# A change to a kernel

A Trainium2 kernel in raw Bass. Each change is traced through the code before it is run; then its result is given, and at the end why.

## The inputs

From the reference program:

~~~python
kernel_name = 'mk_cond_seq_d2_seqx_r4_d025d2'
~~~

The reference program's inputs, by name, type and shape:

~~~text
x: float32 [32, 256, 256]
itok_B_34_63: int32 [32]
fside_Bx16xSxS_0: float32 [32, 16, 256, 256]
condB_safetyscore: float32 [32]
mask_Bx1xSxS_bk0: bool [32, 1, 256, 256]
L0_cond_W_ada: float32 [256, 512]
L0_cond_b_ada: float32 [512]
L0_cond_Wq: float32 [256, 256]
L0_cond_bq: float32 [256]
L0_cond_Wk: float32 [256, 256]
L0_cond_bk: float32 [256]
L0_cond_Wv: float32 [256, 256]
L0_cond_bv: float32 [256]
L0_cond_Wo: float32 [256, 256]
L0_cond_bo: float32 [256]
L0_cond_W1: float32 [256, 1024]
L0_cond_b1: float32 [1024]
L0_cond_W2: float32 [1024, 256]
L0_cond_b2: float32 [256]
L0_cond_g2: float32 [256]
L0_cond_beta2: float32 [256]
L1_cond_U: float32 [256, 32]
L1_cond_V: float32 [256, 32]
L1_cond_safety_bias: float32 [256]
L1_cond_gate_w1: float32 [64, 256]
L1_cond_gate_b1: float32 [64]
L1_cond_gate_w2: float32 [1, 64]
L1_cond_gate_b2: float32 [1]
L1_cond_resp_w: float32 [256, 32]
L1_cond_resp_b: float32 [256]
~~~

## The kernel

This version passes the check below. Parts that the changes do not touch are left out, as marked.

~~~python
from contextlib import ExitStack
import numpy as np
import concourse.bass as bass
from concourse import mybir
F32 = mybir.dt.float32
F32R = mybir.dt.float32r
BF16 = mybir.dt.bfloat16
I32 = mybir.dt.int32
U8 = mybir.dt.uint8
ALU = mybir.AluOpType
ACT = mybir.ActivationFunctionType
P = 128
B, S, D = 32, 256, 256
H, HD = 16, 16
F = 1024
R = 32
GW = 64
QT = S // P
DC = D // P
FC = F // P
HG = 4
NG = H // HG
# ... lines 23 to 36 left out
HI_LO = [(0, 0), (0, 1), (1, 0)]
# ... lines 38 to 40 left out
def f32(a):
    return a.bitcast(F32)
class Batch:
    def __init__(self, off, i=None):
# ... lines 45 to 47 left out
        self.off, self.i = off, i
    def plus(self, k):
        return Batch(self.off + k, self.i)
# ... lines 51 to 58 left out
        for off in range(2):
# ... lines 60 to 62 left out
def attention_block_kernel(nc, x, itok, fside, score, mask, W_ada, b_ada, Wq, bq, Wk, bk, Wv, bv, Wo, bo,
                           W1, b1, W2, b2, g2, beta2, U, V, safety_bias, gate_w1T, gate_b1, gate_w2T, gate_b2,
                           resp_wT, resp_b, freqs, out):
    with ExitStack() as ctx:
        def sb(name, shape, dt=F32):
            return ctx.enter_context(nc.sbuf_tensor(name, shape, dt))
        def sem(name):
            return ctx.enter_context(nc.semaphore(name))
        x2_d = nc.dram_tensor("x2_d", (B, S, D), F32, kind="Internal").ap()
        wq = sb("wq", [P, DC, D]); wqp = sb("wqp", [P, DC, D]); wkp = sb("wkp", [P, DC, D]); wk = sb("wk", [P, DC, D]); wv = sb("wv", [P, DC, D]); wo = sb("wo", [P, DC, D])
        w1 = sb("w1", [P, DC, F]); w2 = sb("w2", [P, FC, D]); wada = sb("wada", [P, 2, 2 * D])
        bqk = sb("bqk", [P, 2, DC]); bqr = sb("bqr", [P, 2, DC]); perm = sb("perm", [P, P]); half = sb("half", [P, 2]); bqm = sb("bqm", [P, 2, DC]); bada = sb("bada", [P, 2 * DC]); b1c = sb("b1c", [P, FC]); b1t = sb("b1t", [P, FC])
        g2c = sb("g2c", [P, DC]); be2c = sb("be2c", [P, DC])
        bvb = sb("bvb", [P, D]); bob = sb("bob", [P, D]); b2b = sb("b2b", [P, D]); cb = sb("cb", [P, D]); cb2 = sb("cb2", [P, D])
        ident = sb("ident", [P, P]); later = sb("later", [P, R, R]); expo = sb("expo", [P, 2, 2])
        frq = sb("frq", [P, 1]); tti = sb("tti", [P, B], I32); ttf = sb("ttf", [P, B]); ang = sb("ang", [P, B])
        turns = sb("turns", [P, 2, B]); red = sb("red", [P, 2, B]); red2 = sb("red2", [P, 2, B])
        sc = sb("sc", [P, 2, B]); sct = sb("sct", [P, 2, B]); emb = sb("emb", [P, 2, B])
        adaS = sb("adaS", [P, DC, B]); adaB = sb("adaB", [P, DC, B])
        scr = sb("scr", [P, B]); modh = sb("modh", [P, B]); modt = sb("modt", [P, B])
# ... lines 83 to 89 stand in the diff
        work = sb("work", [P, 8192])
        qm = work[:, 0:2048].rearrange("p (b a c s) -> p b a c s", b=2, a=2, c=DC)
        kT = work[:, 2048:3072].rearrange("p (b c s) -> p b c s", b=2, c=DC)
        xt = sb("xt", [P, 2, QT, D])
        xt_at = nc.sbuf_base - 4 * 2 * QT * D
        st6 = sb("st6", [P, QT, 6]); mv = sb("mv", [P, QT, 2])
        vpe = sb("vpe", [P, QT]); rstd = sb("rstd", [P, QT]); mneg = sb("mneg", [P, QT]); nmr = sb("nmr", [P, QT])
        xn = sb("xn", [P, QT, D]); xT = sb("xT", [P, DC, S]); xres = sb("xres", [P, 2, QT, D])
        xres_at = nc.sbuf_base - 4 * 2 * QT * D
        vt = sb("vt", [P, 2, QT, H, VW])
        vt_at = nc.sbuf_base - 4 * 2 * QT * H * VW
        mk = sb("mk", [P, 2, QT, S], U8); maskv = sb("maskv", [P, QT, S])
        nmax = sb("nmax", [P, 2, H, QT])
        pv_sb = sb("pv_sb", [P, 2, NG, S]); rec = sb("rec", [P, QT, H]); ctxn = sb("ctxn", [P, QT, D]); ctxT = sb("ctxT", [P, DC, S]); x2s = sb("x2s", [P, 2, QT, D])
        def lay(name, shape, at):
            return nc.alloc_sbuf_tensor_at(name, shape, F32R, offset=at)[:]
        w1s = [lay("w1_high", [P, DC, F], ring_at), lay("w1_rest", [P, DC, F], ring_at + 4 * DC * F)]
        w2s_at = ring_at + 4 * 2 * DC * F
        w2s = [lay("w2_high", [P, FC, D], w2s_at), lay("w2_rest", [P, FC, D], w2s_at + 4 * FC * D)]
        gTs_at = w2s_at + 4 * 2 * FC * D
# ... lines 110 to 116 stand in the diff
            n = int(np.prod(shape))
            i = 0 if place[0] + n <= regions[0].shape[1] else 1
            a = regions[i][:, place[i]:place[i] + n]
            place[i] += n
            if len(shape) == 2:
                return a.rearrange("p (a b) -> p a b", a=shape[0])
            return a.rearrange("p (a b c) -> p a b c", a=shape[0], b=shape[1])
        y2 = carve(2, QT, D)
        yb = carve(2, QT, D)
        yn = carve(QT, D)
        hT = carve(DC, S)
        th = carve(4, 2, S)
        up = carve(4, 2, S)
        gT = carve(FC, S)
        hid = carve(2, QT, D)
        hidT = carve(DC, S)
        rsp = carve(QT, D)
        fin = carve(2, QT, D)
        pooled = sb("pooled", [P, DC]); h1 = sb("h1", [P, GW]); h1w = sb("h1w", [P, GW]); zsum = sb("zsum", [P, 1]); gth = sb("gth", [P, 1]); strg = sb("strg", [P, 2])
        st6b = sb("st6b", [P, QT, 6]); mvb = sb("mvb", [P, 2, QT, 2]); vpeb = sb("vpeb", [P, QT]); rstdb = sb("rstdb", [P, QT]); mnegb = sb("mnegb", [P, QT]); nmrb = sb("nmrb", [P, QT])
        bank = [ctx.enter_context(nc.psum_tensor(f"bank{i}", [P, 512], F32)) for i in range(8)]
        def tiles2(i):
            return bank[i][:].rearrange("p (a s) -> p a s", a=2)
        score_ps = [tiles2(r) for r in range(HG)]
# ... lines 141 to 146 stand in the diff
        s_gcol = sem("s_gcol"); s_gram = sem("s_gram"); s_gii = sem("s_gii"); s_gnrm = sem("s_gnrm"); s_gp = sem("s_gp"); s_grec = sem("s_grec"); s_gcoef = sem("s_gcoef"); s_gprod = sem("s_gprod"); s_gupd = sem("s_gupd"); s_gself = sem("s_gself")
        s_rm = sem("s_rm"); s_rmc = sem("s_rmc")
        s_x = [sem("s_x0"), sem("s_x1")]; s_mk = [sem("s_mk0"), sem("s_mk1")]; s_bias = [sem(f"s_bias{i}") for i in range(RING)]
        s_x2st = [sem("s_x2st0"), sem("s_x2st1")]
        s_maskv = sem("s_maskv"); s_masked = sem("s_masked"); s_pool = sem("s_pool"); s_rstd = sem("s_rstd")
        s_stats6 = sem("s_stats6"); s_stats = sem("s_stats"); s_reduced = sem("s_reduced"); s_ptd = sem("s_ptd"); s_xT = sem("s_xT")
        s_qev = sem("s_qev"); s_kev = sem("s_kev"); s_v = sem("s_v"); s_xres = sem("s_xres"); s_rec = sem("s_rec"); s_ctxn = sem("s_ctxn"); s_x2 = sem("s_x2")
        s_xn = sem("s_xn"); s_exp = sem("s_exp"); s_pta = sem("s_pta"); s_pvc = sem("s_pvc"); s_ctxT = sem("s_ctxT")
        s_qk = sem("s_qk"); s_tp = sem("s_tp"); s_pv = sem("s_pv"); s_xtp = sem("s_xtp"); s_qp = sem("s_qp"); s_kp = sem("s_kp"); s_vp = sem("s_vp"); s_xb = sem("s_xb")
# ... lines 156 to 162 stand in the diff
            return w.rearrange("(c p) n -> p c n", p=P)
        def load_x01(sp, i):
            sp.dma_start(xt[:, i], x[i].rearrange("(t p) d -> p t d", p=P)).then_inc(s_x[i], 16)
        loads_t = [(tti[:], itok.partition_broadcast(P)), (frq[:], freqs.rearrange("(p a) -> p a", a=1)), (scr[:], score.partition_broadcast(P))]
        loads_ada = [(wada[:], columns(W_ada)), (bada[:], b_ada)]
        loads_att = [(wv[:], columns(Wv)), (bvb[:], bv.partition_broadcast(P)), (bob[:], bo.partition_broadcast(P)), (wo[:], columns(Wo)),
                     (uv[:, 0], columns(U)), (uv[:, 1], columns(V))]
        loads_rest = [(dst, src, s_load) for dst, src in [
            (w1[:], W1.rearrange("(c p) n -> p c n", p=P)), (w2[:], W2.rearrange("(c p) n -> p c n", p=P)),
# ... lines 172 to 175 left out
            (respT[:], resp_wT),
# ... lines 177 to 181 left out
        def free_pT(eng, b, h):
            g = h // HG
# ... lines 184 to 187 left out
        def _(sp):
# ... lines 189 to 195 left out
            for t, src in enumerate((bq, bk)):
# ... lines 197 to 259 left out
        def _(pool):
            nc.gpsimd.memset(ident[:], 0.0)
# ... lines 262 to 265 left out
            nc.gpsimd.affine_select(out=ident[:], in_=ident[:], compare_op=ALU.not_equal, fill=1.0, base=0,
                                    pattern=[[-1, P]], channel_multiplier=1)
            nc.gpsimd.affine_select(out=later[:], in_=later[:], compare_op=ALU.is_gt, fill=0.0, base=0,
                                    pattern=[[-1, R], [1, R]], channel_multiplier=0).then_inc(s_const, 1)
# ... lines 270 to 277 left out
            def gs_update(i):
# ... lines 279 to 285 left out
                nc.gpsimd.tensor_tensor(uv[:], uv[:], gprod[:], ALU.add).then_inc(s_gupd, 1)
# ... lines 287 to 312 left out
            def add_mask(b, g):
                slot, h0 = 2 * b.par + g // 2, (g % 2) * HG
                if g % 2 == 0:
                    pool.wait_ge(s_bias[slot], 32 * b.half + 32)
                for qt in range(QT):
                    v = ring[:, slot, qt, h0:h0 + HG]
                    m = maskv[:, qt:qt + 1].to_broadcast([P, HG, S])
# ... lines 320 to 322 left out
            def body(b, n):
                main = n is None or n < B
                step = n is None or n >= 1
# ... lines 326 to 333 left out
                if step:
# ... lines 335 to 338 left out
                if step:
# ... lines 340 to 354 left out
            def add_b2(b):
# ... lines 356 to 358 left out
                nc.gpsimd.tensor_tensor(yb[:, b.par], y2[:, b.par], b2b[:].unsqueeze(1).to_broadcast([P, QT, D]), ALU.add).then_inc(s2_yb, 1)
# ... lines 360 to 366 left out
        def _(dve):
# ... lines 368 to 393 left out
            link(nc.vector.scalar_tensor_tensor(red[:], turns[:], -C1, ang[:].unsqueeze(1).to_broadcast([P, 2, B]), ALU.mult, ALU.add))
# ... lines 395 to 401 left out
            for a in range(2):
                ins = nc.vector.tensor_copy(perm[:].rearrange("p (r a d) -> p a r d", r=HG, a=2)[:, a], ident[:].rearrange("p (d a r) -> p a r d", d=HD, a=2)[:, a])
# ... lines 404 to 406 left out
            for r in range(HG):
                nc.vector.memset(half[32 * r:32 * r + HD, 0:1], 1.0)
                link(nc.vector.memset(half[32 * r:32 * r + HD, 1:2], 0.0))
            def heads_in_rows(w, rows):
                split = w[:].rearrange("p c (n d a r) -> p (c n) a r d", n=DC, d=HD, a=2)
                return split, rows[:].rearrange("p c (n r a d) -> p (c n) a r d", n=DC, d=HD, a=2)
# ... lines 413 to 421 left out
            perm_ps = bank[6][:, 0:2 * DC].rearrange("p (t c) -> p t c", t=2)
# ... lines 423 to 433 left out
            for c in range(DC):
                nc.vector.tensor_scalar(adaS[:, c], bank[5][:, c * B:(c + 1) * B], bada[:, c:c + 1], 1.0, ALU.add, ALU.add)
            for c in range(DC):
                link(nc.vector.tensor_scalar(adaB[:, c], bank[5][:, (DC + c) * B:(DC + c + 1) * B], bada[:, DC + c:DC + c + 1], None, ALU.add))
            def gs_products(b):
                i = b.n
                dve.wait_ge(s_gram, i + 1)
                if b.i is not None or b.off >= 1:
                    dve.wait_ge(s_gcoef, i)
                nc.vector.tensor_copy(gii[:], gs_ps[:, :, bass.ds(i, 1)].rearrange("p a r -> p (a r)"))
                ahead = later[:, bass.ds(i, 1)].to_broadcast([P, 2, R])
                nc.vector.scalar_tensor_tensor(gsb[:], gs_ps, -1.0, ahead, ALU.mult, ALU.mult).then_inc(s_gii, 1)
# ... lines 446 to 461 stand in the diff
                    dve.wait_ge(s_qk, NG * b.n + h // HG + 1)
                for qt in range(QT):
                    v = ring[:, slot, qt, h % CH]
                    if h % HG == 0:
                        dve.wait_ge(s_masked, 2 * NG * b.n + 2 * (h // HG) + qt + 1)
                    dve.nop(nofuse=True)
                    nc.vector.tensor_tensor_reduce(out=v, in0=score_ps[h % HG][:, qt], in1=v, scale=-1.0, scalar=ROW_MAX_NEG,
                                                   op0=ALU.add, op1=ALU.min, accum_out=nmax[:, b.par, h, qt:qt + 1]).then_inc(s_reduced, 1)
            def copy_pT(b, h):
                dve.wait_ge(s_tp, H * b.n + h + 1)
                free_pT(dve, b, h)
                nc.vector.tensor_copy(pT[:, h % (2 * HG)], tp_ps[h % 2]).then_inc(s_ptd, 1)
# ... lines 474 to 478 left out
            def q_out(b, a):
                if a == 0:
                    dve.wait_ge(s_qp, b.n + 1)
                ins = nc.vector.scalar_tensor_tensor(qm[:, b.par, a], prep_ps, half[:, a:a + 1], bqm[:, a].unsqueeze(2).to_broadcast([P, DC, S]),
# ... lines 483 to 485 left out
            def k_out(b):
                dve.wait_ge(s_kp, b.n + 1)
                nc.vector.tensor_tensor(kT[:, b.par], prep_ps, bqk[:, 1].unsqueeze(2).to_broadcast([P, DC, S]), ALU.add).then_inc(s_kev, 1)
# ... lines 489 to 494 left out
            def xres_out(b):
# ... lines 496 to 498 left out
                nc.vector.tensor_tensor(xres[:, b.par], prep_ps, bob[:].unsqueeze(1).to_broadcast([P, QT, D]), ALU.add).then_inc(s_xres, 1)
            def normalise_ctx(b, qt):
                dve.wait_ge(s_cn, 2 * b.n + qt + 1)
                heads = nat_ps[:].rearrange("p (h w) -> p h w", w=VW)
                nc.vector.reciprocal(rec[:, qt].unsqueeze(2), heads[:, :, HD:HD + 1]).then_inc(s_rec, 1)
                dve.wait_ge(s_rec, 2 * b.n + qt + 1)
                nc.vector.tensor_tensor(ctxn[:, qt].rearrange("p (h d) -> p h d", d=HD), heads[:, :, 0:HD],
                                        rec[:, qt].unsqueeze(2).to_broadcast([P, H, HD]), ALU.mult).then_inc(s_ctxn, 1)
# ... lines 507 to 543 left out
            def split_weights(i):
                w, (high, rest) = ((w1, w1s), (w2, w2s))[i]
                dve.wait_ge(s2_w, i + 1)
                nc.vector.tensor_tensor(rest, w[:], f32(high), ALU.subtract).then_inc(s2_wl, 1)
# ... lines 548 to 550 left out
            def body(b, n):
                main = n is None or n < B
                prep = n is None or n + 1 < B
                tail = n is None or n >= 1
# ... lines 555 to 565 left out
                if tail:
# ... lines 567 to 578 left out
                if tail:
# ... lines 580 to 582 left out
                if tail:
# ... lines 584 to 593 left out
                    v_out(b.plus(1))
                if n == B - 2:
                    constants2()
                if main:
                    reduces(b, (12, 13, 14, 15))
                    gs_products(b)
                    if n is None or n + 3 < B:
                        stats(b.plus(3))
                    copy_pT(b, 11)
# ... lines 603 to 612 stand in the diff
            stats2(Batch(0))
            body(Batch(B), B)
            x2_out(Batch(B - 1))
            def hT_rest(b):
                dve.wait_ge(s2_hT, b.n + 1)
                if b.i is not None or b.off >= 2:
                    dve.wait_ge(s2_up, 4 * (b.n - 1))
                nc.vector.tensor_tensor(hTs[1][:, b.par], hT, f32(hTs[0][:, b.par]), ALU.subtract).then_inc(s2_hl, 1)
            def gate_pair(b, j):
                dve.wait_ge(s2_th, 4 * b.n + j + 1)
                if j in U_ACT:
                    dve.wait_ge(s2_ua, u_done(True, b, j))
                else:
                    if b.i is not None or b.off >= 1:
                        dve.wait_ge(s2_g, 4 * (b.n - 1) + j + 1)
                    for f in range(2):
                        ins = nc.vector.tensor_scalar(up[:, j, f], tiles2(j)[:, f], b1c[:, 2 * j + f:2 * j + f + 1], None, ALU.add)
                    ins.then_inc(s2_u, 1)
                    dve.wait_ge(s2_u, u_done(False, b, j))
                if b.i is not None or b.off >= 1:
                    dve.wait_ge(s2_gl, 4 * (b.n - 1) + j + 1)
                nc.vector.scalar_tensor_tensor(gT[:, 2 * j:2 * j + 2], th[:, j], 1.0, up[:, j], ALU.add, ALU.mult).then_inc(s2_g, 1)
            def gT_rest(b, j):
                dve.wait_ge(s2_gh, 4 * b.n + j + 1)
                if b.i is not None or b.off >= 2:
                    dve.wait_ge(s2_dn, b.n - 1)
                pair = slice(2 * j, 2 * j + 2)
                nc.vector.tensor_tensor(gTs[1][:, b.par, pair], gT[:, pair], f32(gTs[0][:, b.par, pair]), ALU.subtract).then_inc(s2_gl, 1)
            def hid_out(b):
                dve.wait_ge(s2_dn, b.n + 1)
# ... lines 643 to 645 left out
                nc.vector.tensor_tensor(hid[:, b.par], tiles2(4), yb[:, b.par], ALU.add).then_inc(s2_hid, 1)
            def gate_hidden(b):
                dve.wait_ge(s2_h1p, b.n + 1)
                nc.vector.scalar_tensor_tensor(h1[:], bank[6][:, 0:GW], 1.0 / S, gb1[:], ALU.mult, ALU.add).then_inc(s2_h1, 1)
            def gate_sum(b):
                dve.wait_ge(s2_h1, b.n + 1)
                if b.i is not None or b.off >= 1:
                    dve.wait_ge(s2_z, b.n)
                dve.nop(nofuse=True)
                nc.vector.scalar_tensor_tensor(h1w[:], h1[:], 0.0, gw2[:], ALU.max, ALU.mult, accum_out=zsum[:]).then_inc(s2_zs, 1)
            def strength(b):
                dve.wait_ge(s2_z, b.n + 1)
                if b.i is not None or b.off >= 1:
                    dve.wait_ge(s2_fin, b.n)
                nc.vector.tensor_scalar(strg[:, b.par:b.par + 1], gth[:], 1.0, modh[:, bass.ds(b.n, 1)], ALU.add, ALU.mult).then_inc(s2_str, 1)
# ... lines 661 to 668 stand in the diff
                    dve.wait_ge(s2_fin, b.n)
                nc.vector.tensor_tensor(rsp[:], tiles2(5), cb[:].unsqueeze(1).to_broadcast([P, QT, D]), ALU.add).then_inc(s2_rs, 1)
            def fin_out(b):
                dve.wait_ge(s2_hid, b.n + 1)
                dve.wait_ge(s2_rs, b.n + 1)
                dve.wait_ge(s2_str, b.n + 1)
                if b.i is not None or b.off >= 2:
                    dve.wait_ge(s_out[b.par], 16 * b.half)
                nc.vector.scalar_tensor_tensor(fin[:, b.par], rsp[:], strg[:, b.par:b.par + 1], hid[:, b.par], ALU.mult, ALU.add).then_inc(s2_fin, 1)
# ... lines 678 to 684 stand in the diff
                tail2 = n is None or n >= 2
                if main:
                    gate_pair(b, 0)
                if tail:
                    gT_rest(b.plus(-1), 3)
                if tail2:
                    hidT_rest(b.plus(-2))
                if n is None or n + 2 < B:
                    stats2(b.plus(2))
                if main:
                    gate_pair(b, 1)
                    gT_rest(b, 0)
                    if n is None or n + 1 < B:
                        hT_rest(b.plus(1))
# ... lines 699 to 705 stand in the diff
                if tail:
# ... lines 707 to 712 stand in the diff
                    gT_rest(b, 2)
            run_batches(dve, 0, 3, B - 3, B + 2, body2)
        @block.scalar
        def _(act):
            for dst, src in loads_att:
                act.dma_start(dst, src).then_inc(s_load_att, 16)
            act.wait_ge(s_red, 1)
            nc.scalar.activation(sc[:], red[:], ACT.Sin).then_inc(s_act0, 1)
            act.wait_ge(s_act0, 1)
# ... lines 722 to 730 left out
            def copy_pT(b, h):
                act.wait_ge(s_tp, H * b.n + h + 1)
                free_pT(act, b, h)
                nc.scalar.activation(pT[:, h % (2 * HG)], tp_ps[h % 2], ACT.Copy).then_inc(s_pta, 1)
            def pv_out(b, g):
# ... lines 736 to 738 left out
                nc.scalar.activation(pv_sb[:, b.par, g], pv_ps, ACT.Copy).then_inc(s_pvc, 1)
            def ctxT_out(b):
                act.wait_ge(s_cT, b.n + 1)
                nc.scalar.activation(ctxT[:], tail_ps, ACT.Copy).then_inc(s_ctxT, 1)
            def column(i):
                return uv[:, :, :, bass.ds(i, 1)].rearrange("p a c r -> p a (c r)")
            def gs_column(i):
                nc.scalar.activation(ucol[:], column(i), ACT.Copy).then_inc(s_gcol, 1)
            def gs_coefficients(i):
                act.wait_ge(s_grec, i + 1)
                for a in range(2):
                    nc.scalar.activation(qcol[:, a], ucol[:, a], ACT.Copy, scale=rnrm[:, a:a + 1])
                    ins = nc.scalar.activation(coef[:, a], gsb[:, a], ACT.Copy, scale=rnrm[:, a:a + 1])
                ins.then_inc(s_gcoef, 1)
            def gs_write(i):
                act.wait_ge(s_gupd, i + 1)
                act.nop(nofuse=True)
                nc.scalar.activation(column(i), qcol[:], ACT.Copy).then_inc(s_gself, 1)
            act.wait_ge(s_load_att, 16 * len(loads_att))
            def yn_out(b):
                act.wait_ge(s2_rstd, b.n + 1)
                act.wait_ge(s_y[b.par], 16 * b.half + 16)
                if b.i is not None or b.off >= 1:
                    act.wait_ge(s2_yt, b.n)
# ... lines 763 to 765 left out
            def split_weights(i):
# ... lines 767 to 769 left out
                nc.scalar.activation(high, w[:], ACT.Copy).then_inc(s2_w, 1)
            def body(b, n):
                main = n is None or n < B
                prep = n is None or n + 1 < B
                tail = n is None or n >= 1
# ... lines 775 to 782 left out
                if tail:
# ... lines 784 to 786 left out
                if tail:
# ... lines 788 to 791 left out
                if tail:
# ... lines 793 to 801 left out
                if tail:
# ... lines 803 to 811 left out
                if tail:
# ... lines 813 to 830 left out
            def hT_out(b):
                act.wait_ge(s2_yt, b.n + 1)
                if b.i is not None or b.off >= 1:
                    act.wait_ge(s2_hl, b.n)
                for c in range(DC):
                    ins = nc.scalar.activation(hT[:, c], tiles2(7)[:, c], ACT.Identity, bias=be2c[:, c:c + 1], scale=g2c[:, c:c + 1])
                ins.then_inc(s2_hf, 1)
                act.wait_ge(s2_hf, b.n + 1)
                if b.i is not None or b.off >= 2:
                    act.wait_ge(s2_up, 4 * (b.n - 1))
                nc.scalar.activation(hTs[0][:, b.par], hT, ACT.Copy).then_inc(s2_hT, 1)
            def tanh_pair(b, j):
                act.wait_ge(s2_up, 4 * b.n + j + 1)
                if b.i is not None or b.off >= 1:
                    act.wait_ge(s2_g, 4 * (b.n - 1) + j + 1)
                for f in range(2):
                    ins = nc.scalar.activation(th[:, j, f], tiles2(j)[:, f], ACT.Tanh, bias=b1t[:, 2 * j + f:2 * j + f + 1], scale=0.5 * GELU_A)
                ins.then_inc(s2_th, 1)
                if j in U_ACT:
                    for f in range(2):
                        ins = nc.scalar.activation(up[:, j, f], tiles2(j)[:, f], ACT.Identity, bias=b1c[:, 2 * j + f:2 * j + f + 1])
                    ins.then_inc(s2_ua, 1)
            def gT_high(b, j):
                act.wait_ge(s2_g, 4 * b.n + j + 1)
                if b.i is not None or b.off >= 2:
                    act.wait_ge(s2_dn, b.n - 1)
                pair = slice(2 * j, 2 * j + 2)
                nc.scalar.activation(gTs[0][:, b.par, pair], gT[:, pair], ACT.Copy).then_inc(s2_gh, 1)
# ... lines 859 to 865 stand in the diff
                    ins = nc.scalar.activation(hidT[:, c], tiles2(6)[:, c], ACT.Copy, accum_out=pooled[:, c:c + 1])
# ... lines 867 to 872 stand in the diff
                    act.wait_ge(s2_str, b.n)
# ... lines 874 to 882 stand in the diff
                tail = n is None or 1 <= n <= B
                tail2 = n is None or n >= 2
                if main:
                    tanh_pair(b, 0)
                if tail:
                    gT_high(b.plus(-1), 3)
                if main:
                    tanh_pair(b, 1)
                    gT_high(b, 0)
# ... lines 892 to 897 stand in the diff
                        yn_out(b.plus(2))
                if tail2:
                    gate2(b.plus(-2))
                if main:
                    tanh_pair(b, 3)
                    gT_high(b, 2)
                if tail:
                    hidT_out(b.plus(-1))
            run_batches(act, 0, 3, B - 3, B + 2, body2)
        @block.tensor
        def _(pe):
            mm = nc.tensor.matmul
            def ada():
                pe.wait_ge(s_emb, 1)
                pe.wait_ge(s_load_ada, 16 * len(loads_ada))
                for n in range(2 * DC):
                    for c in range(2):
                        ins = mm(bank[5][:, n * B:(n + 1) * B], wada[:, c, n * P:(n + 1) * P], emb[:, c], start=(c == 0), stop=(c == 1))
                ins.then_inc(s_adaps, 1)
            def bias_rows():
                pe.wait_ge(s_perm, 1)
                pe.wait_ge(s_load_qkb, 32)
                mm(bank[6][:, 0:2 * DC], perm[:], bqr[:].rearrange("p t c -> p (t c)"), start=True, stop=True).then_inc(s_bqk, 1)
            def gs_gram(b, n):
# ... lines 922 to 925 left out
                    pe.wait_ge(s_gself, b.n)
                for a in range(2):
                    for c in range(DC):
                        ins = mm(gs_ps[:, a], ucol[:, a, c:c + 1].to_broadcast([P, P]), uv[:, a, c], start=(c == 0), stop=(c == DC - 1))
                ins.then_inc(s_gram, 1)
            def response_matrix(step):
                if step == 0:
                    pe.wait_ge(s_gself, R)
# ... lines 934 to 949 stand in the diff
                    pe.wait_ge(s_reduced, 2 * HG * (NG * b.n + g))
                if g == 0:
                    pe.wait_ge(s_kev, b.n + 1)
                c, a = g // 2, g % 2
                for qt in range(QT):
                    for r in range(HG):
                        rows = slice(32 * r, 32 * r + 32)
                        ins = mm(score_ps[r][:, qt], qm[rows, b.par, a, c, qt * P:(qt + 1) * P], kT[rows, b.par, c], start=True, stop=True)
                ins.then_inc(s_qk, 1)
            def transposes(b, h):
# ... lines 960 to 966 left out
                for qt in range(QT):
                    pe.wait_ge(s_exp, 2 * H * b.n + 2 * h + qt + 1)
                    for kt in range(QT):
                        ins = nc.tensor.transpose(tp_ps[h % 2][:, kt, qt * P:(qt + 1) * P], ring[:, slot, qt, h % CH, kt * P:(kt + 1) * P], ident[:])
                ins.then_inc(s_tp, 1)
            def pv(b, g):
                pe.wait_ge(s_pta, copied(ACT_HEADS, b, HG * g + HG - 1))
                pe.wait_ge(s_ptd, copied(DVE_HEADS, b, HG * g + HG - 1))
# ... lines 975 to 988 left out
                for kt in range(QT):
                    for j in range(HG):
                        h = HG * g + j
                        ins = mm(pv_ps[VW * j:VW * (j + 1), :], vt[:, b.par, kt, h], pT[:, h % (2 * HG), kt], start=(kt == 0), stop=(kt == QT - 1))
                ins.then_inc(s_pv, 1)
            def x_transpose(b):
# ... lines 995 to 997 left out
                for c in range(DC):
                    for t in range(QT):
                        ins = nc.tensor.transpose(prep_ps[:, c, t * P:(t + 1) * P], xn[:, t, c * P:(c + 1) * P], ident[:])
                ins.then_inc(s_xtp, 1)
            def project_qk(b, t):
# ... lines 1003 to 1007 left out
                for n in range(DC):
                    for c in range(DC):
                        ins = mm(prep_ps[:, n], w[:, c, n * P:(n + 1) * P], xT[:, c], start=(c == 0), stop=(c == DC - 1))
                ins.then_inc(s_qp if t == 0 else s_kp, 1)
            def project_v(b):
                pe.wait_ge(s_kev, b.n + 1)
                for t in range(QT):
                    for c in range(DC):
                        ins = mm(prep_ps[:, t], xT[:, c, t * P:(t + 1) * P], wv[:, c], start=(c == 0), stop=(c == DC - 1))
                ins.then_inc(s_vp, 1)
            def x_back(b, gram):
                pe.wait_ge(s_v, b.n + 1)
                if gram:
                    pe.wait_ge(s_gii, b.n)
                for t in range(QT):
                    for c in range(DC):
                        ins = nc.tensor.transpose(prep_ps[:, t, c * P:(c + 1) * P], xT[:, c, t * P:(t + 1) * P], ident[:])
                ins.then_inc(s_xb, 1)
            def ctx_natural(b, qt):
# ... lines 1027 to 1030 left out
                for g in range(NG):
                    ins = nc.tensor.transpose(nat_ps[:, g * P:(g + 1) * P], pv_sb[:, b.par, g, qt * P:(qt + 1) * P], ident[:])
                ins.then_inc(s_cn, 1)
            def ctx_transpose(b, main):
# ... lines 1035 to 1037 left out
                for c in range(DC):
                    for t in range(QT):
                        ins = nc.tensor.transpose(tail_ps[:, c, t * P:(t + 1) * P], ctxn[:, t, c * P:(c + 1) * P], ident[:])
                ins.then_inc(s_cT, 1)
            def project_o(b, main):
# ... lines 1043 to 1045 left out
                for t in range(QT):
                    for c in range(DC):
                        ins = mm(tail_ps[:, t], ctxT[:, c, t * P:(t + 1) * P], wo[:, c], start=(c == 0), stop=(c == DC - 1))
# ... lines 1049 to 1059 left out
            def y_transpose(b):
                pe.wait_ge(s2_yn, b.n + 1)
                if b.i is not None or b.off >= 1:
                    pe.wait_ge(s2_hf, b.n)
                for c in range(DC):
                    for t in range(QT):
                        ins = nc.tensor.transpose(tiles2(7)[:, c, t * P:(t + 1) * P], yn[:, t, c * P:(c + 1) * P], ident[:])
                ins.then_inc(s2_yt, 1)
            def body(b, n):
                main = n is None or n < B
                prep = n is None or n + 1 < B
                tail = n is None or n >= 1
# ... lines 1072 to 1082 left out
                if tail:
# ... lines 1084 to 1087 left out
                if tail:
# ... lines 1089 to 1091 left out
                if tail:
# ... lines 1093 to 1105 left out
                if tail:
# ... lines 1107 to 1117 left out
                if n == B:
                    response_matrix(0)
                if tail:
                    project_o(b.plus(-1), main)
                if n == B:
                    y_transpose(Batch(0))
                    response_matrix(1)
                if main:
                    transposes(b, 14)
                if prep:
                    x_back(b.plus(1), True)
# ... lines 1129 to 1140 stand in the diff
                    if b.i is None and b.off == 0:
                        pe.wait_ge(s2_wl, 1)
                if b.i is not None or b.off >= 1:
                    if j in U_ACT:
                        pe.wait_ge(s2_ua, u_done(True, b.plus(-1), j))
                    else:
                        pe.wait_ge(s2_u, u_done(False, b.plus(-1), j))
                for f in range(2):
                    n = 2 * j + f
                    for c in range(DC):
                        for k, (kw, kx) in enumerate(HI_LO):
                            ins = mm(tiles2(j)[:, f], w1s[kw][:, c, n * P:(n + 1) * P], hTs[kx][:, b.par, c],
                                     start=(c == 0 and k == 0), stop=(c == DC - 1 and k == len(HI_LO) - 1))
                ins.then_inc(s2_up, 1)
            def down(b, t):
                if t == 0 and (b.i is not None or b.off >= 1):
                    pe.wait_ge(s2_hid, b.n)
                elif t == 0:
                    pe.wait_ge(s2_wl, 2)
                for f in range(FC):
                    if t == 0 and f % 2 == 0:
                        pe.wait_ge(s2_gl, 4 * b.n + f // 2 + 1)
                    for k, (kx, kw) in enumerate(HI_LO):
                        ins = mm(tiles2(4)[:, t], gTs[kx][:, b.par, f, t * P:(t + 1) * P], w2s[kw][:, f],
                                 start=(f == 0 and k == 0), stop=(f == FC - 1 and k == len(HI_LO) - 1))
                if t == QT - 1:
                    ins.then_inc(s2_dn, 1)
            def hid_transpose(b):
# ... lines 1169 to 1174 stand in the diff
                ins.then_inc(s2_hidp, 1)
            def gate_h1(b):
                pe.wait_ge(s2_hidf, b.n + 1)
# ... lines 1178 to 1194 stand in the diff
                tail = n is None or 1 <= n <= B
                tail2 = n is None or n >= 2
                if main:
                    up_pair(b, 0)
                    up_pair(b, 1)
                    if n is None or n + 1 < B:
                        y_transpose(b.plus(1))
                if tail2:
                    gate_h1(b.plus(-2))
# ... lines 1204 to 1214 stand in the diff
                    hid_transpose(b.plus(-1))
            run_batches(pe, 0, 3, B - 3, B + 2, body2)
_NAMES = ['W_ada', 'b_ada', 'Wq', 'bq', 'Wk', 'bk', 'Wv', 'bv', 'Wo', 'bo', 'W1', 'b1', 'W2', 'b2', 'g2', 'beta2']
def kernel(**inputs):
    import concourse.bacc as _bacc
    from concourse.bass_utils import run_bass_kernel_spmd as _run
    a = {k: np.asarray(v) for k, v in inputs.items()}
    feeds = {
# ... lines 1223 to 1230 left out
    feeds.update({
# ... lines 1232 to 1234 left out
        "freqs": np.exp(np.arange(D // 2, dtype=np.float32) * np.float32(-np.log(10000.0) / (D // 2 - 1))).astype(np.float32),
# ... lines 1236 to 1242 left out
    aps["out"] = nc.dram_tensor("out_0", (B, S, D), F32, kind="ExternalOutput").ap()
# ... lines 1244 to 1246 left out
~~~

## The check

Each version is built for the chip and then run in the instruction-level simulator with its race detector on. The run must end, and the outputs must be finite and agree with the reference within bounds. A version can fail by a data race, a semaphore race, a deadlock, NaN or inf, wrong values, a read of memory that it has not written, or a refusal by the build. The simulator fills memory that was never written with NaN and refuses most reads of bytes that still belong to an earlier tile.

## Change 1, to the kernel above

~~~diff
--- before.py
+++ after.py
@@ -83,7 +83,7 @@
         gw1 = sb("gw1", [P, DC, GW]); gb1 = sb("gb1", [P, GW]); gw2 = sb("gw2", [P, GW]); gb2 = sb("gb2", [P, 1]); gb2h = sb("gb2h", [P, 1])
         uv = sb("uv", [P, 2, DC, R]); ucol = sb("ucol", [P, 2, DC]); gsb = sb("gsb", [P, 2, R]); gii = sb("gii", [P, 2])
         nrm = sb("nrm", [P, 2]); nrme = sb("nrme", [P, 2]); rnrm = sb("rnrm", [P, 2]); qcol = sb("qcol", [P, 2, DC]); gprod = sb("gprod", [P, 2, DC, R]); coef = sb("coef", [P, 2, R])
-        respT = sb("respT", [R, D]); gram = sb("gram", [R, R]); t1 = sb("t1", [R, D]); t2 = sb("t2", [R, D]); uoT = sb("uoT", [R, D]); resp_m = sb("resp_m", [P, DC, D])
+        respT = sb("respT", [R, D]); gram = sb("gram", [R, HG, R]); t1 = sb("t1", [R, D])
         ring = sb("ring", [P, RING, QT, CH, S])
         ring_at = nc.sbuf_base - 4 * RING * QT * CH * S
         pT = sb("pT", [P, 2 * HG, QT, S])
@@ -110,7 +110,8 @@
         gTs = [lay("gT_high", [P, 2, FC, S], gTs_at), lay("gT_rest", [P, 2, FC, S], gTs_at + 4 * 2 * FC * S)]
         hTs = [lay("hT_high", [P, 2, DC, S], vt_at), lay("hT_rest", [P, 2, DC, S], vt_at + 4 * 2 * DC * S)]
         hidTs = [lay("hidT_high", [P, DC, S], xt_at), lay("hidT_rest", [P, DC, S], xt_at + 4 * DC * S)]
-        resp_ms = [lay("resp_m_high", [P, DC, D], xres_at), lay("resp_m_rest", [P, DC, D], xres_at + 4 * DC * D)]
+        us = [lay("u_high", [P, DC, P], xres_at), lay("u_rest", [P, DC, P], xres_at + 4 * DC * P)]
+        ts, zs = lay("t_parts", [P, D], xres_at + 4 * 2 * DC * P), lay("z_parts", [P, S], xres_at + 4 * (2 * DC * P + D))
         regions = [work[:], pT[:].rearrange("p h t s -> p (h t s)")]
         place = [0, 0]
         def carve(*shape):
@@ -141,6 +142,7 @@
         tp_ps = [tiles2(4), tiles2(5)]
         pv_ps, nat_ps, tail_ps = bank[6][:, 0:S], bank[6], tiles2(6)
         prep_ps = tiles2(7)
+        z_ps, t_ps = bank[6][:, S:2 * S], bank[5][:, 0:D]
         gs_ps = bank[7][:, 0:2 * R].rearrange("p (a r) -> p a r", a=2)
         s_load = sem("s_load"); s_load_ada = sem("s_load_ada"); s_load_att = sem("s_load_att"); s_load_t = sem("s_load_t"); s_load_q = sem("s_load_q"); s_load_k = sem("s_load_k"); s_load_qkb = sem("s_load_qkb"); s_perm = sem("s_perm"); s_bqk = sem("s_bqk"); s_const = sem("s_const"); s_dve0 = sem("s_dve0"); s_red = sem("s_red"); s_sin = sem("s_sin"); s_emb = sem("s_emb")
         s_act0 = sem("s_act0"); s_adaps = sem("s_adaps");
@@ -156,7 +158,7 @@
         s_cn = sem("s_cn"); s_cT = sem("s_cT"); s_o = sem("s_o")
         s_y = [sem("s_y0"), sem("s_y1")]; s_out = [sem("s_out0"), sem("s_out1")]
         s2_six = sem("s2_six"); s2_stats = sem("s2_stats"); s2_pool = sem("s2_pool"); s2_rstd = sem("s2_rstd"); s2_yb = sem("s2_yb"); s2_yn = sem("s2_yn")
-        s2_yt = sem("s2_yt"); s2_hT = sem("s2_hT"); s2_up = sem("s2_up"); s2_th = sem("s2_th"); s2_u = sem("s2_u"); s2_ua = sem("s2_ua"); s2_w = sem("s2_w"); s2_wl = sem("s2_wl"); s2_hf = sem("s2_hf"); s2_hl = sem("s2_hl"); s2_gh = sem("s2_gh"); s2_gl = sem("s2_gl"); s2_hidf = sem("s2_hidf"); s2_hidl = sem("s2_hidl"); s2_m = sem("s2_m"); s2_ml = sem("s2_ml"); s2_g = sem("s2_g"); s2_dn = sem("s2_dn")
+        s2_yt = sem("s2_yt"); s2_hT = sem("s2_hT"); s2_up = sem("s2_up"); s2_th = sem("s2_th"); s2_u = sem("s2_u"); s2_ua = sem("s2_ua"); s2_w = sem("s2_w"); s2_wl = sem("s2_wl"); s2_hf = sem("s2_hf"); s2_hl = sem("s2_hl"); s2_gh = sem("s2_gh"); s2_gl = sem("s2_gl"); s2_hidf = sem("s2_hidf"); s2_hidl = sem("s2_hidl"); s2_m = sem("s2_m"); s2_ml = sem("s2_ml"); s2_zp = sem("s2_zp"); s2_zh = sem("s2_zh"); s2_zl = sem("s2_zl"); s2_g = sem("s2_g"); s2_dn = sem("s2_dn")
         s2_hid = sem("s2_hid"); s2_hidp = sem("s2_hidp"); s2_hidT = sem("s2_hidT"); s2_r = sem("s2_r"); s2_h1p = sem("s2_h1p"); s2_h1 = sem("s2_h1"); s2_zs = sem("s2_zs")
         s2_z = sem("s2_z"); s2_str = sem("s2_str"); s2_rs = sem("s2_rs"); s2_fin = sem("s2_fin")
         def columns(w):
@@ -446,16 +448,10 @@
             def gs_reciprocal(i):
                 dve.wait_ge(s_gnrm, i + 1)
                 nc.vector.reciprocal(rnrm[:], nrme[:]).then_inc(s_grec, 1)
-            def response_matrix(step):
-                dve.wait_ge(s_rm, step + 1)
-                if step == 0:
-                    nc.vector.tensor_copy(gram[:], bank[0][0:R, 0:R])
-                    nc.vector.tensor_copy(t1[:], bank[1][0:R, 0:D])
-                    nc.vector.tensor_copy(uoT[:], bank[2][0:R, 0:D]).then_inc(s_rmc, 1)
-                if step == 1:
-                    nc.vector.tensor_copy(t2[:], bank[3][0:R, 0:D]).then_inc(s_rmc, 1)
-                if step == 2:
-                    nc.vector.tensor_copy(resp_m[:], tiles2(1)).then_inc(s_rmc, 1)
+            def response_matrix():
+                dve.wait_ge(s_rm, 1)
+                nc.vector.tensor_copy(gram[:], bank[0][0:R, 0:R].unsqueeze(1).to_broadcast([R, HG, R]))
+                nc.vector.tensor_copy(t1[:], bank[1][0:R, 0:D]).then_inc(s_rmc, 1)
             def reduce_head(b, h):
                 slot = 2 * b.par + h // CH
                 if h % HG == 0:
@@ -603,10 +599,8 @@
                 if prep:
                     reduces(b.plus(1), (0, 1, 2))
                 if n == B:
-                    response_matrix(0)
+                    response_matrix()
                     split_weights(0)
-                    response_matrix(1)
-                    response_matrix(2)
             reduces(first, (0, 1, 2))
             v_out(first)
             run_batches(dve, 0, 3, B - 3, B, body)
@@ -661,8 +655,11 @@
             def hidT_rest(b):
                 dve.wait_ge(s2_hidT, b.n + 1)
                 if b.i is not None or b.off >= 1:
-                    dve.wait_ge(s2_r, b.n)
+                    dve.wait_ge(s2_zp, b.n)
                 nc.vector.tensor_tensor(hidTs[1], hidT, f32(hidTs[0]), ALU.subtract).then_inc(s2_hidl, 1)
+            def z_rest(b):
+                dve.wait_ge(s2_zh, b.n + 1)
+                nc.vector.tensor_tensor(zs[2 * R:4 * R], z_ps[2 * R:4 * R], f32(zs[2 * R:4 * R]), ALU.subtract).then_inc(s2_zl, 1)
             def rsp_out(b):
                 dve.wait_ge(s2_r, b.n + 1)
                 if b.i is not None or b.off >= 1:
@@ -678,7 +675,12 @@
             hT_rest(Batch(0))
             split_weights(1)
             dve.wait_ge(s2_m, 1)
-            nc.vector.tensor_tensor(resp_ms[1], resp_m[:], f32(resp_ms[0]), ALU.subtract).then_inc(s2_ml, 1)
+            nc.vector.tensor_tensor(us[1].rearrange("p c (k r) -> p c k r", k=HG), uv[:, 0].unsqueeze(2).to_broadcast([P, DC, HG, R]),
+                                    f32(us[0]).rearrange("p c (k r) -> p c k r", k=HG), ALU.subtract)
+            for k in (1, 3):
+                rows = slice(R * k, R * (k + 1))
+                ins = nc.vector.tensor_tensor(ts[rows], t_ps[rows], f32(ts[rows]), ALU.subtract)
+            ins.then_inc(s2_ml, 1)
             def body2(b, n):
                 main = n is None or n < B
                 tail = n is None or 1 <= n <= B
@@ -699,7 +701,7 @@
                 if tail2:
                     gate_hidden(b.plus(-2))
                     gate_sum(b.plus(-2))
-                    rsp_out(b.plus(-2))
+                    z_rest(b.plus(-2))
                 if main:
                     gate_pair(b, 2)
                     gT_rest(b, 1)
@@ -707,6 +709,7 @@
                     hid_out(b.plus(-1))
                 if tail2:
                     strength(b.plus(-2))
+                    rsp_out(b.plus(-2))
                     fin_out(b.plus(-2))
                 if main:
                     gate_pair(b, 3)
@@ -859,7 +862,7 @@
             def hidT_out(b):
                 act.wait_ge(s2_hidp, b.n + 1)
                 if b.i is not None or b.off >= 1:
-                    act.wait_ge(s2_r, b.n)
+                    act.wait_ge(s2_zp, b.n)
                     act.wait_ge(s2_h1p, b.n)
                     act.wait_ge(s2_hidl, b.n)
                 for c in range(DC):
@@ -867,6 +870,11 @@
                 ins.then_inc(s2_hidf, 1)
                 act.wait_ge(s2_hidf, b.n + 1)
                 nc.scalar.activation(hidTs[0], hidT, ACT.Copy).then_inc(s2_hidT, 1)
+            def z_high(b):
+                act.wait_ge(s2_zp, b.n + 1)
+                if b.i is not None or b.off >= 1:
+                    act.wait_ge(s2_r, b.n)
+                nc.scalar.activation(zs, z_ps, ACT.Copy).then_inc(s2_zh, 1)
             def gate2(b):
                 act.wait_ge(s2_zs, b.n + 1)
                 if b.i is not None or b.off >= 1:
@@ -874,9 +882,10 @@
                 nc.scalar.activation(gth[:], zsum[:], ACT.Tanh, bias=gb2h[:], scale=0.5).then_inc(s2_z, 1)
             hT_out(Batch(0))
             split_weights(1)
-            act.wait_ge(s_rmc, 3)
+            act.wait_ge(s_rm, 2)
             act.wait_ge(s_x2, B)
-            nc.scalar.activation(resp_ms[0], resp_m[:], ACT.Copy).then_inc(s2_m, 1)
+            nc.scalar.activation(us[0].rearrange("p c (k r) -> p c k r", k=HG), uv[:, 0].unsqueeze(2).to_broadcast([P, DC, HG, R]), ACT.Copy)
+            nc.scalar.activation(ts, t_ps, ACT.Copy).then_inc(s2_m, 1)
             yn_out(Batch(1))
             def body2(b, n):
                 main = n is None or n < B
@@ -892,6 +901,9 @@
                 if main:
                     if n is None or n + 1 < B:
                         hT_out(b.plus(1))
+                if tail2:
+                    z_high(b.plus(-2))
+                if main:
                     tanh_pair(b, 2)
                     gT_high(b, 1)
                     if n is None or n + 2 < B:
@@ -934,16 +946,10 @@
                     pe.wait_ge(s_reduced, 2 * H * B)
                     for c in range(DC):
                         mm(bank[0][0:R, 0:R], uv[:, 1, c], uv[:, 1, c], start=(c == 0), stop=(c == DC - 1))
-                    mm(bank[1][0:R, 0:D], uv[0:R, 0, 0], respT[:], start=True, stop=True)
-                    for c in range(DC):
-                        ins = nc.tensor.transpose(bank[2][0:R, c * P:(c + 1) * P], uv[:, 0, c], ident[:])
+                    ins = mm(bank[1][0:R, 0:D], uv[0:R, 0, 0], respT[:], start=True, stop=True)
                 if step == 1:
                     pe.wait_ge(s_rmc, 1)
-                    ins = mm(bank[3][0:R, 0:D], gram[:], t1[:], start=True, stop=True)
-                if step == 2:
-                    pe.wait_ge(s_rmc, 2)
-                    for c in range(DC):
-                        ins = mm(bank[1][:, c * D:(c + 1) * D], uoT[:, c * P:(c + 1) * P], t2[:], start=True, stop=True)
+                    ins = mm(t_ps, gram[:].rearrange("p k r -> p (k r)"), t1[:], start=True, stop=True)
                 ins.then_inc(s_rm, 1)
             def scores(b, g):
                 if b.i is not None or NG * b.off + g >= 1:
@@ -1129,12 +1135,9 @@
                 if main:
                     transposes(b, 15)
                     pv(b, 2)
-                if n == B:
-                    response_matrix(2)
             run_batches(pe, 0, 3, B - 3, B + 1, body)
             last = Batch(B - 1)
             pe.wait_ge(s_x2, B)
-            pe.wait_ge(s_rmc, 3)
             def up_pair(b, j):
                 if j == 0:
                     pe.wait_ge(s2_hl, b.n + 1)
@@ -1169,6 +1172,7 @@
                 pe.wait_ge(s2_hid, b.n + 1)
                 if b.i is not None or b.off >= 1:
                     pe.wait_ge(s2_h1, b.n)
+                    pe.wait_ge(s2_zl, b.n)
                 for c in range(DC):
                     for t in range(QT):
                         ins = nc.tensor.transpose(tiles2(6)[:, c, t * P:(t + 1) * P], hid[:, b.par, t, c * P:(c + 1) * P], ident[:])
@@ -1178,17 +1182,22 @@
                 for c in range(DC):
                     ins = mm(bank[6][:, 0:GW], pooled[:, c:c + 1].to_broadcast([P, P]), gw1[:, c], start=(c == 0), stop=(c == DC - 1))
                 ins.then_inc(s2_h1p, 1)
-            def response(b):
+            def reduce_z(b):
                 pe.wait_ge(s2_hidl, b.n + 1)
                 if b.i is not None or b.off >= 1:
-                    pe.wait_ge(s2_rs, b.n)
+                    pe.wait_ge(s2_zl, b.n)
                 else:
                     pe.wait_ge(s2_ml, 1)
+                for c in range(DC):
+                    for k, (kw, kx) in enumerate(HI_LO):
+                        ins = mm(z_ps, us[kw][:, c], hidTs[kx][:, c], start=(c == 0 and k == 0), stop=(c == DC - 1 and k == len(HI_LO) - 1))
+                ins.then_inc(s2_zp, 1)
+            def response(b):
+                pe.wait_ge(s2_zl, b.n + 1)
+                if b.i is not None or b.off >= 1:
+                    pe.wait_ge(s2_rs, b.n)
                 for t in range(QT):
-                    for c in range(DC):
-                        for k, (kx, kw) in enumerate(HI_LO):
-                            ins = mm(tiles2(5)[:, t], hidTs[kx][:, c, t * P:(t + 1) * P], resp_ms[kw][:, c],
-                                     start=(c == 0 and k == 0), stop=(c == DC - 1 and k == len(HI_LO) - 1))
+                    ins = mm(tiles2(5)[:, t], zs[:, t * P:(t + 1) * P], ts, start=True, stop=True)
                 ins.then_inc(s2_r, 1)
             def body2(b, n):
                 main = n is None or n < B
@@ -1204,11 +1213,13 @@
                 if tail:
                     down(b.plus(-1), 0)
                 if tail2:
+                    reduce_z(b.plus(-2))
+                if main:
+                    up_pair(b, 2)
+                if tail:
+                    down(b.plus(-1), 1)
+                if tail2:
                     response(b.plus(-2))
-                if main:
-                    up_pair(b, 2)
-                if tail:
-                    down(b.plus(-1), 1)
                 if main:
                     up_pair(b, 3)
                 if tail:
~~~

### Trace

1. Hunks in order.
 - Buffers: `gram` becomes [32, 4, 32]; `t2`, `uoT`, `resp_m` go.
 - Overlays at `xres_at`: `us` (2 × [128, 2, 128]), `ts`, `zs` replace `resp_ms`.
 - PSUM names: `z_ps` is bank 6 columns 256:512, `t_ps` is bank 5 columns 0:256.
 - Semaphores `s2_zp`, `s2_zh`, `s2_zl` are new.
 - DVE `response_matrix()` has one step; `hidT_rest` waits on `s2_zp`; `z_rest` is new; the split now covers `us[1]` and rows of `ts`; `rsp_out` moves behind `strength`.
 - ACT: `hidT_out` waits on `s2_zp`; `z_high` is new; the setup waits `s_rm` 2.
 - PE: steps 0 and 1 are rewritten, step 2 and the `s_rmc` 3 wait go; `hid_transpose` gains `s2_zl`; `reduce_z` and a new `response` replace the old `response`.

2. Does the algebra hold? `us[:, c]` holds U four times, so `z_ps` rows 32k..32k+31 hold the same z. `zs` is the rounded z everywhere, then rows 64:128 become the remainder. `ts` is the rounded t, then rows 32:64 and 96:128 become the remainder. Contracting 128 rows gives zh·th + zh·tl + zl·th + zl·tl = z·t. The old product was U·(gramᵀ·t1), and `t_ps` is gramᵀ·t1 four times over. The values agree.

3. Do the overlays fit? `xres` holds 2·2·256 = 1024 words. `us` takes 512, `ts` 256 (512..767), `zs` 256 (768..1023). Exactly full. ACT waits `s_x2` for B before its first write there, as before for `resp_ms`. Closed.

4. Who writes each new operand first? `gram` and `t1` are copied after `s_rm` 1, and PE step 1 waits `s_rmc` 1. ACT waits `s_rm` 2, so `t_ps` exists; PE had waited `s_gself` R before step 0, so `uv` is final. DVE waits `s2_m` 1, whose increment is on ACT's second instruction; the ScalarE queue is strict FIFO, and the increment on the later activation follows the `us[0]` one. `ins.then_inc(s2_ml, 1)` is on the last subtraction, and PE's `reduce_z` for batch 0 waits `s2_ml` 1. Row slices start at 32, 64 and 96, with both inputs in the same quadrant. The PSUM tensor input is one per instruction. Legal.

5. Is the removed `s_rmc` 3 wait needed? It guarded banks 0 to 3 before `up_pair(0, 0)`. DVE now reads only banks 0 and 1, under `s_rmc` 1, and PE passed that wait in step 1. Banks 2 and 3 are no longer used there. Bank 5: step 1 comes after `project_o` of batch 31, which needs every head copied out of the transpose banks. `response` of batch 0 writes bank 5 after `s2_zl` 1, which DVE issues after its `t_ps` reads, themselves after `s2_m`. Closed.

6. Can body2 deadlock? In trip b = 2, PE runs up 0, up 1, `y_transpose(3)`, `gate_h1(0)`, `down(1, 0)`, `reduce_z(0)`, up 2, `down(1, 1)`, `response(0)`, up 3, `hid_transpose(1)`. `reduce_z(0)` needs `s2_hidl` 1, from DVE's early `hidT_rest(0)`. ACT's `z_high(0)` comes after `hT_out(3)` and needs `s2_zp` 1. DVE's `z_rest(0)` comes before `gate_pair(2, 2)`, which needs up 2, and PE reaches that without needing `z_rest(0)`. `response(0)` needs `s2_zl` 1. `rsp_out(0)` stands after `hid_out(1)`, whose `s2_dn` 2 comes from `down(1, 1)` ahead of `response(0)`. In trip 3 `z_high(1)` wants `s2_r` 1, already given. No cycle.

7. Are the new buffers protected against the next batch? `zs` is rewritten after `s2_r` ≥ b.n. `hidTs` is rewritten by ACT and DVE after `s2_zp` ≥ b.n, its reader on PE being `reduce_z`. `hid_transpose(1)` overwrites all of bank 6 after `s2_h1` 1 and `s2_zl` 1, which cover the readers of batch 0. Closed.

8. Bank 6 within one batch is now shared. `gate_h1(0)` writes columns 0:64, and DVE reads them in `nc.vector.scalar_tensor_tensor(h1[:], bank[6][:, 0:GW], ...)`, incrementing `s2_h1`. `reduce_z(0)` then writes columns 256:512 of the same bank, all quadrants. Is the DVE read finished by then? The waits of `reduce_z` are `s2_hidl` b.n + 1 and `s2_zl` b.n (or `s2_ml` 1). `s2_hidl` comes from `hidT_rest(b-2)`, which DVE issues before `gate_hidden(b-2)`. `s2_zl` b.n is the previous batch's. The only printed PE wait on `s2_h1` is in `hid_transpose`, at the end of the trip.

9. Could an instruction between them order it? `down(b-1, 0)` waits `s2_hid` for batch b-2, done in the previous trip, and `s2_gl` up to 4·(b-1) + 4, which is `gT_rest(b-1, 3)`, DVE's earliest part of the trip. `gate_hidden` comes after `gate_pair(b, 1)`, `gT_rest(b, 0)` and `hT_rest(b+1)`. Nothing orders them. In the last trip, n = 33, `main` and `tail` are false: PE issues `gate_h1(31)` and next `reduce_z(31)`. `s2_hidl` 32 can be reached before `gate_h1(31)` even ends, so six matmuls go into bank 6 right while DVE, released by `s2_h1p` 32, reads it.

10. Do disjoint columns save it? The Trainium skill's PSUM page says that TensorE writing and VectorE reading one bank and quadrant at once raise `PSUM_COLLISION`, even at disjoint columns, and that synchronisation is to be by bank. The old `response` wrote bank 5, so this pair was absent. ACT's `z_high` read of bank 6 is likewise not ordered with `gate_hidden`'s read, as it waits only `s2_zp` and the earlier `s2_r`.

11. Weighing: values, space, order of setup and liveness hold. The unordered bank 6 pair, `reduce_z` write against `gate_hidden` read, exists in every batch and is nearly forced in the last trip. The forecast is a PSUM bank conflict reported as a data race.

Verdict before the run: it fails with a data race (chance of passing: 12 in 100).

### Result

The version failed with a data race.

~~~text
PsumBankConflict: PSUM bank conflict (core 0): DVE READ(bank6) and the earlier PE WRITE(bank6) both use PSUM bank 6, partitions 0-31, and nothing orders them: the earlier instruction is PE instruction #5609 and engine DVE is only synchronized with PE instructions through #5579.
Prior Instruction I-7103 :  PE Matmult out=[dt.float32@bank6_set+256:[[512, 128], [1, 256]]] in=[dt.float32r@hidT_high_57_set+256:[[512, 128], [1, 256]], dt.float32r@u_rest_60_set+128:[[256, 128], [1, 128]]] start_tensor_calc=False stop_tensor_calc=True tile_size=(128, 128) tile_position=(0, 0)  update:S[s2_zp]++1
Current Instruction I-2264 : DVE TensorScalarPtr wait:S[s2_h1p]>=1 out=[dt.float32@h1_set:[[64, 128], [1, 64]]] in=[dt.float32@bank6_set:[[512, 128], [1, 64]], 0.00390625, dt.float32@gb1_set:[[64, 128], [1, 64]]] op0=AluOpType.mult reverse0=False op1=AluOpType.add reverse1=False apply_transpose=False is_tensor_scalar_addr=False is_scalar_tensor_tensor=True is_tensor_tensor_scan=False negate_second_output=False  update:S[s2_h1]++1
~~~

## Trying a fix

Steps 8 and 9 found it: DVE I-2264, waiting s2_h1p>=1, is `gate_hidden` of batch 0, and PE I-7103 (#5609), updating s2_zp, is the last matmul of `reduce_z`. DVE is synchronized only through PE #5579. `reduce_z` must wait for this batch's `s2_h1`.

~~~diff
--- before.py
+++ after.py
@@ -1185,4 +1185,5 @@
             def reduce_z(b):
                 pe.wait_ge(s2_hidl, b.n + 1)
+                pe.wait_ge(s2_h1, b.n + 1)
                 if b.i is not None or b.off >= 1:
                     pe.wait_ge(s2_zl, b.n)
~~~

`s2_h1` is raised by the bank 6 read itself, so `reduce_z` writes after it. `z_high` waits `s2_zp` and so follows the read too. The new risk is a deadlock, but everything DVE awaits before `gate_hidden` in a trip comes from `up_pair` 0 and 1, `y_transpose` and `gate_h1`, all ahead on PE. Later `s2_h1` increments need the next `gate_h1`. A hidden second fault remains possible in the new setup, though its printed waits look complete. Chance of passing: 88 in 100.

The patched version passed the check.

The pass confirms, in the simulator, that the added `s2_h1` wait cures the fault; the patched version was not run on a chip. It gives up the overlap of `reduce_z` with the DVE work from after `hidT_rest` through `gate_hidden`. The forecast's "everything DVE awaits" is too wide: `hT_rest`, for one, waits `s2_hT` from ACT, and the body of `stats2` is left out. The `s2_h1` wait in `hid_transpose` is now redundant, though harmless.

## Why change 1 failed

The rule is to order PSUM accesses by bank and quadrant, not by column. It comes from the message and from the Trainium skill's PSUM page, which measured the collision on silicon, with the reads mostly wrong. A chip would be harmed whenever the two accesses overlap in time. Before the change `response` wrote bank 5, and the next PE write to bank 6, `hid_transpose`, waited on `s2_h1`.

The trace in hindsight. The forecast before the run was right. Steps 8 and 9 decided it and hold: they compared the waits of `reduce_z` with DVE's order of `hidT_rest` and `gate_hidden`. Step 5's remark on `project_o` rests partly on left-out lines. Step 10's second pair, `z_high` reading against `gate_hidden` reading, is real in the failing code, though no message names it. The patched version does not have it, because `s2_zp` now follows `s2_h1`. Its pass supports, in the simulator, the closures on overlays, liveness and values.

To carry over. When a new matmul output goes into the unused columns of a shared PSUM bank, list every other engine's earlier access to any column of that bank in the quadrants that the matmul writes, and find what orders it: a wait on that access's completion, or on something that itself comes after that completion. A semaphore that the same engine posts earlier in its queue does not cover the read.
